# A change to a kernel

A Trainium2 kernel in raw Bass. Each change is traced through the code before it is run; then its result is given, and at the end why.

## The inputs

From the reference program:

~~~python
kernel_name = 'mk_vit_tower_cls_d1_tok_img512_r4_f68a9a'
~~~

The reference program's inputs, by name, type and shape:

~~~text
x: float32 [8, 32, 32, 29]
cls_tok: float32 [1, 1, 128]
L0_tok_W: float32 [29, 128]
L0_attn_qkv_w: float32 [384, 128]
L0_attn_qkv_b: float32 [384]
L0_attn_out_w: float32 [128, 128]
L0_attn_out_b: float32 [128]
L0_ffn_ln1_g: float32 [128]
L0_ffn_ln1_b: float32 [128]
L0_ffn_wq: float32 [128, 128]
L0_ffn_wk: float32 [128, 128]
L0_ffn_wv: float32 [128, 128]
L0_ffn_wo: float32 [128, 128]
L0_ffn_ln2_g: float32 [128]
L0_ffn_ln2_b: float32 [128]
L0_ffn_wr: float32 [128, 64]
L0_ffn_w1: float32 [64, 128, 512]
L0_ffn_b1: float32 [64, 512]
L0_ffn_w2: float32 [64, 512, 128]
L0_ffn_b2: float32 [64, 128]
~~~

## The kernel

This version passes the check below. Parts that the changes do not touch are left out, as marked.

~~~python
from contextlib import ExitStack
import numpy as np
import concourse.bass as bass
from concourse import mybir
ALU = mybir.AluOpType
ACT = mybir.ActivationFunctionType
AX_X = mybir.AxisListType.X
F32 = mybir.dt.float32
F32R = mybir.dt.float32r
BF16 = mybir.dt.bfloat16
I32 = mybir.dt.int32
U32 = mybir.dt.uint32
P = 128
D = 128
H = 8
C = D // H
B = 8
S = 1024
NC = S // P
NT = NC + 1
F_IN = 29
E = 64
F = 512
FC = F // P
TOPK = 2
CAP = 2 * (B * (S + 1) * TOPK // E)
SLOTS = E * CAP
SC = CAP // P
EPS = 1e-5
SCALE = 1.0 / C ** 0.5
RSQRT_GUESS = 0x5F3759DF
OUT_OF_BOUNDS = float(1 << 20)
HALF = 64
GRP = 3 * C
def build(nc, x, cls_tok, pe, tokW, wq1, wk1, wv1, bq1, bk1, bv1, wo1, bo1,
# ... lines 36 to 38 left out
    with ctx:
        def sb(name, shape, dt=F32):
            return ctx.enter_context(nc.sbuf_tensor(name, shape, dt))
        def psum(name, shape):
            return ctx.enter_context(nc.psum_tensor(name, shape, F32))
        def sem(name):
            return ctx.enter_context(nc.semaphore(name))
        slots_in = nc.dram_tensor("slots_in", [SLOTS, D], F32).ap()
        slots_out = nc.dram_tensor("slots_out", [SLOTS, D], F32).ap()
# ... lines 48 to 68 left out
        c2 = sb("c2", [P, D])
        wrt = sb("wrt", [P, E])
        b1t = sb("b1t", [P, FC, E])
        clst = sb("clst", [P, D])
        res = sb("res", [P, B, NT, D])
        gidx = sb("gidx", [P, B, NT, TOPK], U32)
        gate = sb("gate", [P, B, NT, TOPK])
        xT = sb("xT", [F_IN, S])
        hb = sb("hb", [P, NT, D])
        G = sb("G", [P, NT, D])
        N = sb("N", [P, NT, D])
        st = sb("st", [P, NT, 6])
        sm = sb("sm", [P, 8, NT])
        smi = sb("smi", [P, NT], I32)
        nT = sb("nT", [P, NT, P])
        qh = sb("qh", [P, S], F32R)
        ql = sb("ql", [P, S], F32R)
        kh = sb("kh", [P, S], F32R)
        kl = sb("kl", [P, S], F32R)
        qst = sb("qst", [P, H // 2, S], F32R)
        kst = sb("kst", [P, H // 2, S], F32R)
        vt = sb("vt", [P, NC, H, 32])
        vcb = sb("vcb", [P, D])
        qkc = sb("qkc", [P, 2])
        bd = sb("bd", [P, 2, H])
        bdh = sb("bdh", [P, 2, H], F32R)
        bdl = sb("bdl", [P, 2, H], F32R)
        mxu = sb("mxu", [P, H, NC, 3])
        mr = sb("mr", [P, H, NC], F32R)
        mT = sb("mT", [NC, 2, P], F32R)
        pck = sb("pck", [P, H, NC])
        pr = sb("pr", [P, 4, S])
        avs = sb("avs", [P, 2, 256])
        U = sb("U", [P, NC, H, C])
        Ut = sb("Ut", [P, NC, H, C])
        den = sb("den", [P, NC, H])
        ctxT = sb("ctxT", [P, NT, P])
        csc = sb("csc", [H, 8])
        pc = sb("pc", [H, S])
        pcT = sb("pcT", [P, NC, H])
        cm = sb("cm", [H, D])
        x2 = sb("x2", [P, NT, D])
        lg = sb("lg", [P, NT, E])
# ... lines 112 to 122 left out
        zeros = N[:, 0:SC, :]
        w1t = [nT[:, 0:4, :].rearrange("p c s -> p (c s)"), nT[:, 4:8, :].rearrange("p c s -> p (c s)")]
        w2t = [ctxT[:, 0:4, :], ctxT[:, 4:8, :]]
        xin = [N[:, 0:4, :], N[:, 4:8, :]]
# ... lines 127 to 130 left out
        yout = [hb[:, 0:4, :], hb[:, 4:8, :]]
        rows = [N, G, x2, nT]
        fin = [hb, ctxT]
        tick = sb("tick", [P, 1])
        gi = sb("gi", [P, 2, NT, TOPK], U32)
        gg = sb("gg", [P, 2, NT, TOPK])
        psS = psum("psS", [P, 2, S])
        psM = psum("psM", [P, 2, 512])
        psV = psum("psV", [P, 512])
        psX = psum("psX", [P, 512])
        m8 = psM[:, :, :].rearrange("p i (c d) -> p (i c) d", d=D)
        xc = psX[:, 0:1]
        xq, xk = psX[:, 2:3], psX[:, 3:4]
        xcc = psX[0:H, 4:5]
        xct = psX[:, 6:7]
        xpt = psX[:, 64:64 + NC * H]
        xvc = psX[:, 128:256]
        xck = psX[:, 256:256 + NC * H]
        xo = psX[0:H, 256:384]
        xm = psX[0:NC, 384:512]
        xav = psX[:, 128:384]
        xpr = psX[0:1, 384:512]
        xn9 = psX[:, 0:128]
        xlg = psX[:, 128:128 + E]
        xps = psX[:, 256:256 + E]
        names = """const clear cls init zeroed x emb embr chain n nt nT q k v hi qkl vt bd stk ckp ck cqp cm ce ctp
            ct co cmk ccp cc p1 p1u mr mtp mT mrow0 mrow1 p2 exp av avs avt u pd pe ctx cxp cxT o or x2 x2p x2T
            lgp oh pos rr gd ge sidx scat
            wa0 wa1 wb0 wb1 bb0 bb1 xi0 xi1 tp xt hp gl yp yo yst0 yst1 done
            tick gi ga0 ga1 fin out0 out1 outf x2f ysf""".split()
        s = {n: sem("s_" + n) for n in names}
        CHAIN = 142
        CONSTS = 26
        STK = 16 * 6 * H
        U_HEAD = 2 * NC
        T_ATT = H * NC
        block = ctx.enter_context(nc.Block())
        @block.sync
        def _(sp):
            loads = [(ident[:, :], ident_d), (headmask[:, :], headmask_d), (headmaskT[:, :], headmaskT_d),
                     (iota1[:, :], iota_d), (valid[:, :], valid_d), (pe_t[:, :, :], pe), (tokw[:, :], tokW),
                     (wq[:, 0, :], wq1), (wk[:, 0, :], wk1), (wv[:, 0, :], wv1), (wo[:, 0, :], wo1),
                     (wq[:, 1, :], wq2), (wk[:, 1, :], wk2), (wv[:, 1, :], wv2), (wo[:, 1, :], wo2),
                     (bq[:, :], bq1), (bk[:, :], bk1), (bv[:, :], bv1.broadcast_to([P, D])),
                     (bo[:, :], bo1.broadcast_to([P, D])), (g1[:, :], ln1g), (c1[:, :], ln1b),
                     (g2[:, :], ln2g.broadcast_to([P, D])), (c2[:, :], ln2b.broadcast_to([P, D])),
                     (wrt[:, :], wr), (lower[:, :], lower_d), (b1t[:, :, :], b1)]
            assert len(loads) == CONSTS
            for dst, src in loads:
                sp.dma_start(dst, src).then_inc(s["const"], 16)
            sp.wait_ge(s["clear"], 1)
            sp.dma_start(clst[0:1, :], cls_tok).then_inc(s["cls"], 16)
            for e in range(E):
                sp.dma_start(slots_in[e * CAP:(e + 1) * CAP, :].rearrange("(p c) d -> p (c d)", p=P),
                             zeros).then_inc(s["zeroed"], 16)
            sp.wait_ge(s["init"], 1)
            with sp.Fori(0, B) as b:
                sp.wait_ge(s["emb"], b + 1)
                sp.dma_start(xT[:, :], x[:, bass.ds(b * S, S)]).then_inc(s["x"], 16)
                for a in range(2):
                    J = 2 * b + a
                    for src, dst, parts, ready, n in ((qh, qst, (0, 1), "hi", 1), (ql, qst, (2,), "qkl", 1),
                                                      (kh, kst, (0, 2), "hi", 2), (kl, kst, (1,), "qkl", 2)):
                        sp.wait_ge(s[ready], 2 * J + n)
                        for h in range(H):
                            for r in parts:
                                p0 = HALF * (h % 2) + C * r
                                sp.dma_start(dst[p0:p0 + C, h // 2, :].bitcast(F32),
                                             src[C * h:C * h + C, :].bitcast(F32)).then_inc(s["stk"], 16)
                    for h in range(H):
                        sp.wait_ge(s["mT"], J * H + h + 1)
                        p0 = HALF * (h % 2) + GRP
                        sp.dma_start(qst[p0:p0 + 1, h // 2, :].bitcast(F32),
                                     mT[:, h % 2, :].bitcast(F32)).then_inc(s["mrow%d" % (h % 2)], 16)
            sp.wait_ge(s["rr"], B + 1)
            sp.wait_ge(s["scat"], 16 * B * NT * TOPK)
            with sp.Fori(0, E // 2) as g:
                for i in range(2):
                    e = 2 * g + i
                    sp.wait_ge(s["tp"], e + 1)
                    sp.dma_start(xin[i], slots_in[bass.ds(e * CAP, CAP), :].rearrange("(c p) d -> p c d", p=P)
                                 ).then_inc(s["xi%d" % i], 16)
                    sp.wait_ge(s["hp"], FC * (e + 1))
                    sp.dma_start(w1t[i], w1[bass.ds(e * D, D), :]).then_inc(s["wa%d" % i], 16)
                for i in range(2):
                    e = 2 * g + i
                    sp.wait_ge(s["yp"], e + 1)
                    sp.wait_ge(s["yo"], e + 1)
                    sp.dma_start(w2t[i], w2[bass.ds(e * P, P), :].rearrange("p (f d) -> p f d", d=D)).then_inc(
                        s["wb%d" % i], 16)
                    sp.dma_start(b2t[i], b2[bass.ds(e, 1), :].broadcast_to([P, D])).then_inc(s["bb%d" % i], 16)
            sp.sem_inc(s["outf"], 2)
            with sp.Fori(0, B // 2) as g:
                for i in range(2):
                    b = 2 * g + i
                    sp.wait_ge(s["fin"], b + 3)
                    sp.dma_start(out[bass.ds(b, 1), 1:S + 1, :].rearrange("o (c p) d -> p (o c) d", p=P),
                                 fin[i][:, 1:NT, :]).then_inc(s["out%d" % i], 16)
                    sp.dma_start(out[bass.ds(b, 1), 0, :], fin[i][0:1, 0, :]).then_inc(s["out%d" % i], 16)
                for i in range(2):
                    sp.wait_ge(s["out%d" % i], 32 * g + 32)
                    sp.sem_inc(s["outf"], 1)
            for i in range(2):
                sp.wait_ge(s["out%d" % i], 32 * (B // 2))
        @block.tensor
        def _(pe_):
            pe_.wait_ge(s["const"], 16 * CONSTS)
            pe_.wait_ge(s["init"], 1)
            pe_.sem_inc(s["emb"], 1)
            with pe_.Fori(0, B) as b:
                pe_.wait_ge(s["x"], 16 * b + 16)
                pe_.wait_ge(s["rr"], b + 1)
                for c in range(NC):
                    mm = pe_.matmul(m8[:, c, :], xT[:, c * P:(c + 1) * P], tokw[:, :], start=True, stop=True)
                mm.then_inc(s["emb"], 1)
                for a in range(2):
                    J = 2 * b + a
                    pe_.wait_ge(s["n"], J + 1)
                    for c in range(NC):
                        pe_.transpose(psS[:, 0, c * P:(c + 1) * P], N[:, 1 + c, :], ident[:, :])
                    pe_.transpose(xc, N[0:1, 0, :], ident[0:1, 0:1]).then_inc(s["nt"], 1)
                    pe_.wait_ge(s["nT"], J + 1)
                    for ws, col, half, done in ((wq, xq, 1, "q"), (wk, xk, 0, "k")):
                        pe_.matmul(col, ws[:, a, :], nT[:, 0, 0:1], start=True, stop=True)
                        for i in range(2):
                            mm = pe_.matmul(psS[:, half, 512 * i:512 * i + 512], ws[:, a, :],
                                            nT[:, 1 + 4 * i:5 + 4 * i, :].rearrange("p c s -> p (c s)"),
                                            start=True, stop=True)
                        mm.then_inc(s[done], 1)
                    if a == 0:
                        pe_.wait_ge(s["embr"], b + 1)
                    for c in range(NC):
                        pe_.matmul(m8[:, c, :], nT[:, 1 + c, :], wv[:, a, :], start=True, stop=True)
                    pe_.wait_ge(s["bd"], J + 1)
                    pe_.matmul(xvc, nT[:, 0, 0:1].broadcast_to([P, P]), wv[:, a, :], start=True,
                               stop=True).then_inc(s["v"], 1)
                    pe_.wait_ge(s["vt"], J + 1)
                    pe_.wait_ge(s["hi"], 2 * J + 2)
                    pe_.wait_ge(s["qkl"], 2 * J + 2)
                    for c in range(NC):
                        o = xck[:, c * H:(c + 1) * H]
# ... lines 272 to 274 left out
                        mm = pe_.matmul(o, ql[:, cs], bdh[:, 1, :], start=False, stop=True)
                    mm.then_inc(s["ckp"], 1)
                    for i in range(2):
                        cs = slice(512 * i, 512 * i + 512)
                        o = psM[0:H, i, :]
                        pe_.matmul(o, bdh[:, 0, :], kh[:, cs], start=True, stop=False)
                        pe_.matmul(o, bdh[:, 0, :], kl[:, cs], start=False, stop=False)
                        pe_.matmul(o, bdl[:, 0, :], kh[:, cs], start=False, stop=True)
                    pe_.wait_ge(s["ck"], J + 1)
                    pe_.matmul(xcc, bd[:, 0, :], qkc[:, 1:2], start=True, stop=True).then_inc(s["cqp"], 1)
                    pe_.wait_ge(s["ce"], J + 1)
                    for c in range(NC):
                        mm = pe_.matmul(xpt[:, c * H:(c + 1) * H], pc[:, c * P:(c + 1) * P], ident[0:H, 0:H],
                                        start=True, stop=True)
                    mm.then_inc(s["ctp"], 1)
                    pe_.wait_ge(s["ct"], J + 1)
                    for c in range(NC):
                        mm = pe_.matmul(xo, pcT[:, c, :], vt[:, c, :, 0:C], start=(c == 0), stop=(c == NC - 1))
                    mm.then_inc(s["co"], 1)
                    pe_.wait_ge(s["cmk"], J + 1)
                    pe_.matmul(xct, cm[:, :], ones_f[0:H, :], start=True, stop=True).then_inc(s["ccp"], 1)
                    pe_.wait_ge(s["cc"], J + 1)
                    pe_.wait_ge(s["stk"], STK * (J + 1))
                    def maxima(h, c):
                        p0 = HALF * (h % 2)
                        for i in range(2):
                            u = U_HEAD * h + 2 * c + i
                            if u >= 2:
                                pe_.wait_ge(s["p1u"], J * (U_HEAD * H) + u - 1)
                            pe_.matmul(psM[:, i, :], qst[p0:p0 + GRP, h // 2, c * P:(c + 1) * P],
                                       kst[p0:p0 + GRP, h // 2, 512 * i:512 * i + 512],
                                       start=True, stop=True).then_inc(s["p1"], 1)
                    def turn_maxima(h):
                        pe_.wait_ge(s["mr"], J * H + h + 1)
                        if h >= 3:
                            pe_.wait_ge(s["u"], J * H + h - 2)
                        pe_.transpose(xm, mr[:, h, :].bitcast(F32), ident[:, :]).then_inc(s["mtp"], 1)
                    def scores(h, c):
                        p0 = HALF * (h % 2)
                        t = NC * h + c
                        if c == 0:
                            pe_.wait_ge(s["mrow%d" % (h % 2)], 16 * (J * (H // 2) + h // 2 + 1))
                        if t >= 2:
                            pe_.wait_ge(s["exp"], J * T_ATT + t - 1)
                        for i in range(2):
                            mm = pe_.matmul(psS[:, t % 2, 512 * i:512 * i + 512],
                                            kst[p0:p0 + GRP + 1, h // 2, c * P:(c + 1) * P],
                                            qst[p0:p0 + GRP + 1, h // 2, 512 * i:512 * i + 512],
                                            start=True, stop=True)
                        mm.then_inc(s["p2"], 1)
                    def values(h, c):
                        t = NC * h + c
                        pe_.wait_ge(s["exp"], J * T_ATT + t + 1)
                        if c == 0 and h >= 1:
                            pe_.wait_ge(s["avs"], J * H + h)
                        for j in range(4):
                            mm = pe_.matmul(psV[32 * j:32 * j + 32, 0:256], vt[:, c, h, :],
                                            pr[:, t % 4, 256 * j:256 * j + 256],
                                            start=(c == 0), stop=(c == NC - 1))
                        mm.then_inc(s["av"], 1)
                    def turn_values(h):
                        pe_.wait_ge(s["avs"], J * H + h + 1)
                        if h + 2 < H:
                            pe_.wait_ge(s["mT"], J * H + h + 3)
                        elif h == H - 1:
                            pe_.wait_ge(s["u"], J * H + h)
                        pe_.transpose(xav[:, 0:P], avs[:, h % 2, 0:P], ident[:, :])
                        pe_.transpose(xav[:, P:2 * P], avs[:, h % 2, P:2 * P], ident[:, :]).then_inc(s["avt"], 1)
                    for c in range(NC):
                        maxima(0, c)
                    turn_maxima(0)
                    for c in range(NC):
                        maxima(1, c)
                    for h in range(H):
                        for c in range(NC):
                            if h + 2 < H:
                                maxima(h + 2, c)
                            scores(h, c)
                            if c >= 1:
                                values(h, c - 1)
                            elif h >= 1:
                                values(h - 1, NC - 1)
                            if c == 1 and h + 1 < H:
                                turn_maxima(h + 1)
                            if c == 3 and h >= 1:
                                turn_values(h - 1)
                    values(H - 1, NC - 1)
                    turn_values(H - 1)
                    pe_.wait_ge(s["ctx"], J + 1)
                    for c in range(NC):
                        mm = pe_.transpose(psS[:, 0, c * P:(c + 1) * P],
                                           U[:, c, :, :].rearrange("p h c -> p (h c)"), ident[:, :])
                    mm.then_inc(s["cxp"], 1)
                    pe_.wait_ge(s["cxT"], J + 1)
                    pe_.matmul(xpr, ctxT[:, 0, 0:1], wo[:, a, :], start=True, stop=True)
                    for c in range(NC):
                        mm = pe_.matmul(m8[:, c, :], ctxT[:, 1 + c, :], wo[:, a, :], start=True, stop=True)
                    mm.then_inc(s["o"], 1)
                pe_.wait_ge(s["x2"], b + 1)
                pe_.transpose(xn9, x2[:, 0, :], ident[:, :])
                for c in range(NC):
                    mm = pe_.transpose(psS[:, 1, c * P:(c + 1) * P], x2[:, 1 + c, :], ident[:, :])
                mm.then_inc(s["x2p"], 1)
                pe_.wait_ge(s["x2T"], b + 1)
                pe_.matmul(xlg, nT[:, 0, :], wrt[:, :], start=True, stop=True)
                for c in range(NC):
                    mm = pe_.matmul(psM[:, 0, c * E:(c + 1) * E], nT[:, 1 + c, :], wrt[:, :], start=True, stop=True)
                mm.then_inc(s["lgp"], 1)
                pe_.wait_ge(s["oh"], b + 1)
                for c in range(NT):
                    o = xps if c == 0 else psM[:, 1, (c - 1) * E:c * E]
                    pe_.matmul(o, lower[:, :], ohs[:, c, :], start=True, stop=False)
                    mm = pe_.matmul(o, ones_bf[:, :], run[:, c, :], start=False, stop=True)
# ... lines 388 to 392 left out
            def turn_slots(e, g, i):
                pe_.wait_ge(s["xi%d" % i], 16 * g + 16)
                pe_.wait_ge(s["xt"], e + 1)
                for c in range(SC):
                    mm = pe_.transpose(psX[:, c * P:(c + 1) * P], xin[i][:, c, :], ident[:, :])
                mm.then_inc(s["tp"], 1)
            def up(e, g, i):
                pe_.wait_ge(s["xt"], e + 2)
                pe_.wait_ge(s["wa%d" % i], 16 * g + 16)
                for f in range(FC):
                    pe_.wait_ge(s["gl"], FC * e + f + 1)
                    pe_.matmul(psS[:, f // 2, 512 * (f % 2):512 * (f % 2) + 512], w1t[i][:, f:F:FC], xinT[i],
                               start=True, stop=True).then_inc(s["hp"], 1)
            def down(e, g, i):
                pe_.wait_ge(s["gl"], FC * (e + 2))
                pe_.wait_ge(s["wb%d" % i], 16 * g + 16)
                pe_.wait_ge(s["yo"], e + 1)
                for c in range(SC):
                    for f in range(FC):
                        mm = pe_.matmul(psM[:, i, c * P:(c + 1) * P], hid[i][:, f, c * P:(c + 1) * P],
                                        w2t[i][:, f, :], start=(f == 0), stop=(f == FC - 1))
                mm.then_inc(s["yp"], 1)
# ... lines 415 to 422 left out
        def _(act):
            act.wait_ge(s["const"], 16 * CONSTS)
            with act.Fori(0, B) as b:
                for a in range(2):
                    J = 2 * b + a
                    act.wait_ge(s["nt"], J + 1)
                    for dst, src in ((nT[:, 0, 0:1], xc), (nT[:, 1:NT, :].rearrange("p c s -> p (c s)"), psS[:, 0, :])):
                        if a == 0:
                            ins = act.activation(dst, src, ACT.Copy)
                        else:
                            ins = act.activation(dst, src, ACT.Identity, bias=c1[:, 0:1], scale=g1[:, 0:1])
                    ins.then_inc(s["nT"], 1)
                    act.wait_ge(s["q"], J + 1)
                    act.activation(qh[:, :], psS[:, 1, :], ACT.Identity,
                                   bias=bq[:, 0:1] if a == 0 else 0.0).then_inc(s["hi"], 1)
                    act.wait_ge(s["k"], J + 1)
                    act.activation(kh[:, :], psS[:, 0, :], ACT.Identity,
                                   bias=bk[:, 0:1] if a == 0 else 0.0).then_inc(s["hi"], 1)
                    act.wait_ge(s["cm"], J + 1)
                    act.activation(csc[:, 4:5], csc[:, 0:1], ACT.Exp, bias=csc[:, 2:3], scale=SCALE)
                    act.activation(pc[:, :], psM[0:H, :, :].rearrange("h i s -> h (i s)"), ACT.Exp,
                                   bias=csc[:, 2:3], scale=SCALE, accum_out=csc[:, 3:4]).then_inc(s["ce"], 1)
                    for t in range(T_ATT):
                        act.wait_ge(s["p2"], J * T_ATT + t + 1)
                        if t >= 4:
                            act.wait_ge(s["av"], J * T_ATT + t - 3)
                        act.activation(pr[:, t % 4, :], psS[:, t % 2, :], ACT.Exp, scale=SCALE).then_inc(s["exp"], 1)
                    act.wait_ge(s["pd"], J + 1)
                    act.activation(pck[:, :, :], pck[:, :, :], ACT.Exp, scale=SCALE).then_inc(s["pe"], 1)
                    act.wait_ge(s["cxp"], J + 1)
                    act.activation(ctxT[:, 1:NT, :].rearrange("p c s -> p (c s)"), psS[:, 0, :],
                                   ACT.Copy).then_inc(s["cxT"], 1)
                act.wait_ge(s["x2p"], b + 1)
                act.activation(nT[:, 0, :], xn9, ACT.Copy)
                act.activation(nT[:, 1:NT, :].rearrange("p c s -> p (c s)"), psS[:, 1, :],
                               ACT.Copy).then_inc(s["x2T"], 1)
                act.wait_ge(s["gd"], b + 1)
                act.activation(rt[:, 1, :], rt[:, 0, :], ACT.Exp).then_inc(s["ge"], 1)
            act.sem_inc(s["gl"], FC)
            with act.Fori(0, E // 2) as g:
                for i in range(2):
                    e = 2 * g + i
                    act.wait_ge(s["yp"], e + 1)
                    for f in range(FC):
                        act.wait_ge(s["hp"], FC * (e + 2) + f + 1)
                        act.activation(hid[i][:, f, :], psS[:, f // 2, 512 * (f % 2):512 * (f % 2) + 512],
                                       ACT.Gelu_apprx_tanh, bias=b1t[:, f, bass.ds(e, 1)]).then_inc(s["gl"], 1)
        @block.vector
        def _(dve):
            linked = [0, 0]
            def link(ins):
                linked[0] += 1
                ins.then_inc(s["chain"], 1)
                dve.wait_ge(s["chain"], linked[1] + linked[0])
            def norm(src, dst):
                for c in range(NT):
                    ins = dve.bn_stats(st[:, c, :], src[:, c, :])
# ... lines 480 to 489 left out
                link(dve.tensor_scalar(v[4].bitcast(I32), smi[:, :], -1.0, float(RSQRT_GUESS), ALU.mult, ALU.add))
                for _ in range(4):
                    link(dve.tensor_tensor(v[5], v[4], v[4], ALU.mult))
                    link(dve.tensor_tensor(v[7], v[5], v[2], ALU.mult))
                    link(dve.tensor_scalar(v[5], v[7], -0.5, 1.5, ALU.mult, ALU.add))
                    link(dve.tensor_tensor(v[4], v[4], v[5], ALU.mult))
                for c in range(NT):
                    ins = dve.tensor_scalar(dst[:, c, :], src[:, c, :], sm[:, 6, c:c + 1], sm[:, 4, c:c + 1],
                                            ALU.subtract, ALU.mult)
                return ins
            dve.memset(N[:, :, :], 0.0)
            dve.memset(clst[:, :], 0.0).then_inc(s["clear"], 1)
            dve.memset(ones_bf[:, :], 1.0)
            dve.memset(ones_f[:, :], 1.0)
            dve.memset(run[:, :, :], 0.0)
            dve.memset(vt[:, :, :, :], 0.0).then_inc(s["clear"], 1)
            dve.wait_ge(s["clear"], 2)
            dve.memset(vt[:, :, :, C:C + 1], 1.0)
            dve.memset(nT[:, 0, :], 0.0)
            dve.memset(ctxT[:, 0, :], 0.0)
            dve.memset(kst[:, :, :].bitcast(F32), -1.0).then_inc(s["init"], 1)
            dve.wait_ge(s["const"], 16 * CONSTS)
            dve.wait_ge(s["cls"], 16)
            dve.wait_ge(s["zeroed"], 16 * E)
            dve.sem_inc(s["rr"], 1)
            with dve.Fori(0, B) as b:
                linked[0], linked[1] = 0, b * CHAIN
                dve.wait_ge(s["emb"], b + 2)
                dve.tensor_copy(hb[:, 0, :], clst[:, :])
                link(dve.tensor_tensor(hb[:, 1:NT, :], m8, pe_t[:, :, :], ALU.add))
                dve.sem_inc(s["embr"], 1)
                for a in range(2):
                    J = 2 * b + a
                    if a == 0:
                        norm(hb, N).then_inc(s["n"], 1)
                        dve.wait_ge(s["n"], J + 1)
                        link(dve.tensor_tensor(hb[:, :, :], hb[:, :, :],
                                               bo[:, :].unsqueeze(1).broadcast_to([P, NT, D]), ALU.add))
                    else:
                        link(norm(hb, G))
                        norm(G, N).then_inc(s["n"], 1)
                    dve.wait_ge(s["q"], J + 1)
                    dve.wait_ge(s["hi"], 2 * J + 1)
                    dve.scalar_tensor_tensor(ql[:, :], psS[:, 1, :], bq[:, 0:1] if a == 0 else 0.0,
                                             qh[:, :].bitcast(F32), ALU.add, ALU.subtract).then_inc(s["qkl"], 1)
                    dve.wait_ge(s["k"], J + 1)
                    dve.tensor_scalar(qkc[:, 0:1], xq, bq[:, 0:1] if a == 0 else 0.0, None, ALU.add)
                    link(dve.tensor_scalar(qkc[:, 1:2], xk, bk[:, 0:1] if a == 0 else 0.0, None, ALU.add))
                    dve.tensor_scalar(bd[:, 0, :], headmask[:, :], qkc[:, 0:1], None, ALU.mult)
                    link(dve.tensor_scalar(bd[:, 1, :], headmask[:, :], qkc[:, 1:2], None, ALU.mult))
                    link(dve.tensor_copy(bdh[:, :, :], bd[:, :, :]))
                    dve.tensor_tensor(bdl[:, :, :], bd[:, :, :], bdh[:, :, :].bitcast(F32),
                                      ALU.subtract).then_inc(s["bd"], 1)
                    dve.wait_ge(s["hi"], 2 * J + 2)
                    dve.scalar_tensor_tensor(kl[:, :], psS[:, 0, :], bk[:, 0:1] if a == 0 else 0.0,
                                             kh[:, :].bitcast(F32), ALU.add, ALU.subtract).then_inc(s["qkl"], 1)
                    dve.wait_ge(s["v"], J + 1)
                    mv4 = m8.rearrange("p c (h e) -> p c h e", h=H)
                    if a == 0:
                        dve.tensor_tensor(vcb[:, :], xvc, bv[:, :], ALU.add)
                        for c in range(NC):
                            ins = dve.tensor_tensor(vt[:, c, :, 0:C], mv4[:, c], bv[:, :].rearrange(
                                "p (h e) -> p h e", h=H), ALU.add)
                    else:
                        dve.tensor_copy(vcb[:, :], xvc)
                        ins = dve.tensor_copy(vt[:, :, :, 0:C], mv4)
                    ins.then_inc(s["vt"], 1)
                    dve.wait_ge(s["ckp"], J + 1)
                    dve.tensor_copy(mxu[:, :, :, 2], xck.rearrange("p (c h) -> p h c", h=H)).then_inc(s["ck"], 1)
                    dve.wait_ge(s["cqp"], J + 1)
                    dve.tensor_copy(csc[:, 0:1], xcc)
                    link(dve.tensor_reduce(csc[:, 1:2], psM[0:H, :, :].rearrange("h i s -> h (i s)"), AX_X, ALU.max))
                    link(dve.tensor_tensor(csc[:, 5:6], csc[:, 1:2], csc[:, 0:1], ALU.max))
                    dve.tensor_scalar(csc[:, 2:3], csc[:, 5:6], -SCALE, None, ALU.mult).then_inc(s["cm"], 1)
                    dve.wait_ge(s["ce"], J + 1)
                    link(dve.tensor_tensor(csc[:, 6:7], csc[:, 3:4], csc[:, 4:5], ALU.add))
                    dve.reciprocal(csc[:, 7:8], csc[:, 6:7])
                    dve.wait_ge(s["ctp"], J + 1)
                    dve.tensor_copy(pcT[:, :, :], xpt.rearrange("p (c h) -> p c h", h=H)).then_inc(s["ct"], 1)
                    dve.wait_ge(s["co"], J + 1)
                    link(dve.scalar_tensor_tensor(cm[:, :], vcb[0:H, :], csc[:, 4:5], xo, ALU.mult, ALU.add))
                    dve.scalar_tensor_tensor(cm[:, :], cm[:, :], csc[:, 7:8], headmaskT[:, :], ALU.mult,
                                             ALU.mult).then_inc(s["cmk"], 1)
                    dve.wait_ge(s["ccp"], J + 1)
                    dve.tensor_copy(ctxT[:, 0, 0:1], xct).then_inc(s["cc"], 1)
                    def maxima(h, c):
                        for i in range(2):
                            u = U_HEAD * h + 2 * c + i
                            dve.wait_ge(s["p1"], J * (U_HEAD * H) + u + 1)
                            ins = dve.tensor_reduce(mxu[:, h, c, i:i + 1], psM[:, i, :], AX_X, ALU.max)
                            ins.then_inc(s["p1u"], 1)
                        if c == NC - 1:
                            dve.wait_ge(s["p1u"], J * (U_HEAD * H) + u + 1)
                            dve.tensor_reduce(mr[:, h, :], mxu[:, h, :, :], AX_X, ALU.max).then_inc(s["mr"], 1)
                    def turn_maxima(h):
                        dve.wait_ge(s["mtp"], J * H + h + 1)
                        if h >= 2:
                            dve.wait_ge(s["mrow%d" % (h % 2)], 16 * (J * (H // 2) + h // 2))
                        dve.tensor_copy(mT[:, h % 2, :], xm).then_inc(s["mT"], 1)
                    def take_values(h):
                        dve.wait_ge(s["av"], J * T_ATT + NC * (h + 1))
                        dve.tensor_copy(avs[:, h % 2, :], psV[:, 0:256]).then_inc(s["avs"], 1)
                    def split_values(h):
                        dve.wait_ge(s["avt"], J * H + h + 1)
                        v4 = xav.rearrange("p (i j e) -> p j i e", i=2, j=4)
                        dve.tensor_copy(U[:, :, h, :].rearrange("p (j i) e -> p j i e", i=2), v4[:, :, :, 0:C])
                        dve.tensor_copy(den[:, :, h].rearrange("p (j i) -> p j i", i=2),
                                        v4[:, :, :, C]).then_inc(s["u"], 1)
                    for c in range(NC):
                        maxima(0, c)
                    turn_maxima(0)
                    for c in range(NC):
                        maxima(1, c)
                    for h in range(H):
                        for c in range(NC):
                            if h + 2 < H:
                                maxima(h + 2, c)
                            if c == 1 and h + 1 < H:
                                turn_maxima(h + 1)
                            if c == 0 and h >= 1:
                                take_values(h - 1)
                            if c == 3 and h >= 1:
                                split_values(h - 1)
                    take_values(H - 1)
                    dve.tensor_tensor(pck[:, :, :], mxu[:, :, :, 2], mr[:, :, :].bitcast(F32),
                                      ALU.subtract).then_inc(s["pd"], 1)
                    split_values(H - 1)
                    dve.wait_ge(s["pe"], J + 1)
                    dve.wait_ge(s["u"], J * H + H)
                    dve.tensor_tensor(den[:, :, :], den[:, :, :], pck[:, :, :].rearrange("p h c -> p c h"), ALU.add)
                    for c in range(NC):
                        ins = dve.tensor_tensor(Ut[:, c, :, :], vcb[:, :].rearrange("p (h e) -> p h e", h=H),
                                                pck[:, :, c].unsqueeze(2).broadcast_to([P, H, C]), ALU.mult)
                    link(ins)
                    dve.tensor_tensor(U[:, :, :, :], U[:, :, :, :], Ut[:, :, :, :], ALU.add)
                    link(dve.reciprocal(den[:, :, :], den[:, :, :]))
                    dve.tensor_tensor(U[:, :, :, :].rearrange("p c h e -> p (c h) e"),
                                      U[:, :, :, :].rearrange("p c h e -> p (c h) e"),
                                      den[:, :, :].rearrange("p c h -> p (c h)").unsqueeze(2).broadcast_to(
                                          [P, NC * H, C]), ALU.mult).then_inc(s["ctx"], 1)
                    dve.wait_ge(s["o"], J + 1)
                    t = hb if a == 0 else G
                    dve.tensor_tensor(t[0:1, 0, :], xpr, t[0:1, 0, :], ALU.add)
                    link(dve.tensor_tensor(t[:, 1:NT, :], m8, t[:, 1:NT, :], ALU.add))
# ... lines 634 to 642 left out
                dve.tensor_copy(lg[:, 0, :], xlg)
                link(dve.tensor_copy(lg[:, 1:NT, :], psM[:, 0, :].rearrange("p (c e) -> p c e", e=E)))
                dve.tensor_copy(run[:, 0, :], run[:, NT, :])
                for c in range(NT):
# ... lines 647 to 664 left out
                dve.tensor_copy(pos[:, 0, :], xps)
                link(dve.tensor_copy(pos[:, 1:NT, :], psM[:, 1, :].rearrange("p (c e) -> p c e", e=E)))
                dve.sem_inc(s["rr"], 1)
                for k in range(TOPK):
# ... lines 669 to 699 left out
            with dve.Fori(0, E // 2) as g:
# ... lines 701 to 705 left out
                for i in range(2):
# ... lines 707 to 709 left out
                    dve.wait_ge(s["ysf"], e + 1)
                    dve.tensor_tensor(yout[i], psM[:, i, :].rearrange("p (c d) -> p c d", d=D),
                                      b2t[i].unsqueeze(1).broadcast_to([P, SC, D]), ALU.add).then_inc(s["yo"], 1)
            dve.sem_inc(s["fin"], 2)
# ... lines 714 to 738 left out
        def _(pool):
            pool.wait_ge(s["zeroed"], 16 * E)
            pool.memset(tick[:, :], 0.0).then_inc(s["tick"], 1)
            pool.wait_ge(s["tick"], 1)
            pool.sem_inc(s["x2f"], 1)
            pool.sem_inc(s["ysf"], 2)
            last_slot = pool.to_reg(SLOTS - 1)
            with pool.Fori(0, B) as b:
                pool.wait_ge(s["sidx"], b + 1)
                pool.wait_ge(s["tick"], b + 1)
                pool.tensor_tensor(tick[:, :], tick[:, :], tick[:, :], ALU.mult).then_inc(s["tick"], 1)
                for c in range(NT):
                    for k in range(TOPK):
                        pool.indirect_dma_start(
                            out=slots_in, out_offset=bass.IndirectOffsetOnAxis(ap=sidx[:, c, k:k + 1], axis=0),
                            in_=x2[:, c, :], in_offset=None, bounds_check=last_slot,
                            oob_is_err=False).then_inc(s["scat"], 16)
                pool.wait_ge(s["scat"], 16 * NT * TOPK * b + 16 * NT * TOPK)
                pool.sem_inc(s["x2f"], 1)
            with pool.Fori(0, E // 2) as g:
                for i in range(2):
                    e = 2 * g + i
                    pool.wait_ge(s["yo"], e + 3)
                    pool.dma_start(slots_out[bass.ds(e * CAP, CAP), :].rearrange("(c p) d -> p c d", p=P),
                                   yout[i]).then_inc(s["yst%d" % i], 16)
                for i in range(2):
                    pool.wait_ge(s["yst%d" % i], 16 * g + 16)
                    pool.sem_inc(s["ysf"], 1)
            pool.wait_ge(s["yst0"], 16 * (E // 2))
            pool.wait_ge(s["yst1"], 16 * (E // 2))
            with pool.Fori(0, B // 2) as g:
                for i in range(2):
                    b = 2 * g + i
                    pool.wait_ge(s["gi"], b + 1)
                    pool.wait_ge(s["fin"], 2 * g + 2)
                    pool.wait_ge(s["tick"], B + 1 + b)
                    pool.tensor_tensor(tick[:, :], tick[:, :], tick[:, :], ALU.mult).then_inc(s["tick"], 1)
                    for c in range(NT):
                        for k in range(TOPK):
                            pool.indirect_dma_start(
                                out=rows[2 * i + k][:, c, :], out_offset=None, in_=slots_out,
                                in_offset=bass.IndirectOffsetOnAxis(ap=gi[:, i, c, k:k + 1], axis=0),
                                bounds_check=last_slot, oob_is_err=False).then_inc(s["ga%d" % i], 16)
def position_encoding():
    import math
    position = np.arange(2 * S, dtype=np.float32)[:, None]
    div_term = np.exp(np.arange(0, D, 2, dtype=np.float32) * (-math.log(10000.0) / D))
    pe = np.zeros((2 * S, D), dtype=np.float32)
    pe[:, 0::2] = np.sin(position * div_term)
    pe[:, 1::2] = np.cos(position * div_term)
    return pe[:S]
def kernel(**inputs):
# ... lines 791 to 794 left out
    def row(a):
        return a.reshape(1, -1)
    def col(a):
        return a.reshape(-1, 1)
    wqkv = i["L0_attn_qkv_w"].reshape(H, 3, C, D)
    bqkv = i["L0_attn_qkv_b"].reshape(H, 3, C)
    arrays = {
# ... lines 802 to 820 left out
        "iota_d": np.tile(np.arange(1, E + 1, dtype=np.float32), (P, 1)),
# ... lines 822 to 825 left out
    for name, a in arrays.items():
        a = np.ascontiguousarray(a)
        named["in_" + name] = a
        args[name] = nc.dram_tensor("in_" + name, a.shape, mybir.dt.from_np(a.dtype), kind="ExternalInput").ap()
    args["out"] = nc.dram_tensor("out_0", (B, S + 1, D), F32, kind="ExternalOutput").ap()
# ... lines 831 to 834 left out
~~~

## The check

Each version is built for the chip and then run in the instruction-level simulator with its race detector on. The run must end, and the outputs must be finite and agree with the reference within bounds. A version can fail by a data race, a semaphore race, a deadlock, NaN or inf, wrong values, a read of memory that it has not written, or a refusal by the build. The simulator fills memory that was never written with NaN and refuses most reads of bytes that still belong to an earlier tile. The race detector takes semaphore waits and drains, with what follows from them, as order. Queue order serves between TensorE's matmuls and transposes, except in the row-tile case below; on another engine it does not order a compute instruction's write after an earlier compute instruction's read, whatever the distance. It also counts as data races, when nothing orders them, two engines on one PSUM bank and 32-partition quadrant, reads included; two matmuls from different row tiles of one tiling mode into one bank and quadrant; and two Pool instructions in which different Q7 cores both read or both write the same 16 partitions, the cores being counted from each operand's start partition. A wait on an engine's compute instruction covers its earlier compute instructions. Most reads of SBUF or PSUM bytes last written under another tensor's name are refused, padding included.

## Change 1, to the kernel above

~~~diff
--- before.py
+++ after.py
@@ -86,7 +86,8 @@
         kh = sb("kh", [P, S], F32R)
         kl = sb("kl", [P, S], F32R)
         qst = sb("qst", [P, H // 2, S], F32R)
-        kst = sb("kst", [P, H // 2, S], F32R)
+        kst = sb("kst", [P, H, S], F32R)
+        zrow = sb("zrow", [4 * NC, P])
         vt = sb("vt", [P, NC, H, 32])
         vcb = sb("vcb", [P, D])
         qkc = sb("qkc", [P, 2])
@@ -153,7 +154,7 @@
         xn9 = psX[:, 0:128]
         xlg = psX[:, 128:128 + E]
         xps = psX[:, 256:256 + E]
-        names = """const clear cls init zeroed x emb embr chain n nt nT q k v hi qkl vt bd stk ckp ck cqp cm ce ctp
+        names = """const clear minus cls init zeroed x emb embr chain n nt nT q k v hi qkl vt bd stk ckp ck cqp cm ce ctp
             ct co cmk ccp cc p1 p1u mr mtp mT mrow0 mrow1 p2 exp av avs avt u pd pe ctx cxp cxT o or x2 x2p x2T
             lgp oh pos rr gd ge sidx scat
             wa0 wa1 wb0 wb1 bb0 bb1 xi0 xi1 tp xt hp gl yp yo yst0 yst1 done
@@ -161,7 +162,7 @@
         s = {n: sem("s_" + n) for n in names}
         CHAIN = 142
         CONSTS = 26
-        STK = 16 * 6 * H
+        STK = 16 * (6 * H + 2)
         U_HEAD = 2 * NC
         T_ATT = H * NC
         block = ctx.enter_context(nc.Block())
@@ -184,18 +185,24 @@
                 sp.dma_start(slots_in[e * CAP:(e + 1) * CAP, :].rearrange("(p c) d -> p (c d)", p=P),
                              zeros).then_inc(s["zeroed"], 16)
             sp.wait_ge(s["init"], 1)
+            for h in range(H):
+                p0 = HALF * (h % 2) + GRP
+                sp.dma_start(kst[p0:p0 + 1, h, :].bitcast(F32), mT[:, 0, :].bitcast(F32)).then_inc(s["minus"], 16)
             with sp.Fori(0, B) as b:
                 sp.wait_ge(s["emb"], b + 1)
                 sp.dma_start(xT[:, :], x[:, bass.ds(b * S, S)]).then_inc(s["x"], 16)
                 for a in range(2):
                     J = 2 * b + a
+                    sp.wait_ge(s["hi"], 2 * J + 1)
+                    for p0 in (GRP, HALF + GRP):
+                        sp.dma_start(qst[p0:p0 + 1, :, :].bitcast(F32), zrow[:, :]).then_inc(s["stk"], 16)
                     for src, dst, parts, ready, n in ((qh, qst, (0, 1), "hi", 1), (ql, qst, (2,), "qkl", 1),
                                                       (kh, kst, (0, 2), "hi", 2), (kl, kst, (1,), "qkl", 2)):
                         sp.wait_ge(s[ready], 2 * J + n)
                         for h in range(H):
                             for r in parts:
                                 p0 = HALF * (h % 2) + C * r
-                                sp.dma_start(dst[p0:p0 + C, h // 2, :].bitcast(F32),
+                                sp.dma_start(dst[p0:p0 + C, h if dst is kst else h // 2, :].bitcast(F32),
                                              src[C * h:C * h + C, :].bitcast(F32)).then_inc(s["stk"], 16)
                     for h in range(H):
                         sp.wait_ge(s["mT"], J * H + h + 1)
@@ -236,6 +243,7 @@
         def _(pe_):
             pe_.wait_ge(s["const"], 16 * CONSTS)
             pe_.wait_ge(s["init"], 1)
+            pe_.wait_ge(s["minus"], 16 * H)
             pe_.sem_inc(s["emb"], 1)
             with pe_.Fori(0, B) as b:
                 pe_.wait_ge(s["x"], 16 * b + 16)
@@ -296,13 +304,12 @@
                     pe_.wait_ge(s["cc"], J + 1)
                     pe_.wait_ge(s["stk"], STK * (J + 1))
                     def maxima(h, c):
-                        p0 = HALF * (h % 2)
                         for i in range(2):
                             u = U_HEAD * h + 2 * c + i
                             if u >= 2:
                                 pe_.wait_ge(s["p1u"], J * (U_HEAD * H) + u - 1)
-                            pe_.matmul(psM[:, i, :], qst[p0:p0 + GRP, h // 2, c * P:(c + 1) * P],
-                                       kst[p0:p0 + GRP, h // 2, 512 * i:512 * i + 512],
+                            pe_.matmul(psM[:, i, :], qst[:, h // 2, c * P:(c + 1) * P],
+                                       kst[:, h, 512 * i:512 * i + 512],
                                        start=True, stop=True).then_inc(s["p1"], 1)
                     def turn_maxima(h):
                         pe_.wait_ge(s["mr"], J * H + h + 1)
@@ -310,7 +317,6 @@
                             pe_.wait_ge(s["u"], J * H + h - 2)
                         pe_.transpose(xm, mr[:, h, :].bitcast(F32), ident[:, :]).then_inc(s["mtp"], 1)
                     def scores(h, c):
-                        p0 = HALF * (h % 2)
                         t = NC * h + c
                         if c == 0:
                             pe_.wait_ge(s["mrow%d" % (h % 2)], 16 * (J * (H // 2) + h // 2 + 1))
@@ -318,8 +324,8 @@
                             pe_.wait_ge(s["exp"], J * T_ATT + t - 1)
                         for i in range(2):
                             mm = pe_.matmul(psS[:, t % 2, 512 * i:512 * i + 512],
-                                            kst[p0:p0 + GRP + 1, h // 2, c * P:(c + 1) * P],
-                                            qst[p0:p0 + GRP + 1, h // 2, 512 * i:512 * i + 512],
+                                            kst[:, h, c * P:(c + 1) * P],
+                                            qst[:, h // 2, 512 * i:512 * i + 512],
                                             start=True, stop=True)
                         mm.then_inc(s["p2"], 1)
                     def values(h, c):
@@ -507,9 +513,13 @@
             dve.memset(vt[:, :, :, C:C + 1], 1.0)
             dve.memset(nT[:, 0, :], 0.0)
             dve.memset(ctxT[:, 0, :], 0.0)
-            dve.memset(kst[:, :, :].bitcast(F32), -1.0).then_inc(s["init"], 1)
+            dve.memset(zrow[:, :], 0.0)
+            dve.memset(mT[:, :, :].bitcast(F32), -1.0)
+            dve.memset(qst[:, :, :].bitcast(F32), 0.0)
+            dve.memset(kst[:, :, :].bitcast(F32), 0.0).then_inc(s["init"], 1)
             dve.wait_ge(s["const"], 16 * CONSTS)
             dve.wait_ge(s["cls"], 16)
+            dve.wait_ge(s["minus"], 16 * H)
             dve.wait_ge(s["zeroed"], 16 * E)
             dve.sem_inc(s["rr"], 1)
             with dve.Fori(0, B) as b:
~~~

### Trace

1. The diff, hunk by hunk.
 - `kst` grows from `[P, H // 2, S]` to `[P, H, S]` (16384 to 32768 bytes a partition); new `zrow` `[32, 128]` (512 bytes).
 - New semaphore `minus`; `STK` goes from 16·48 = 768 to 16·50 = 800.
 - SP prologue: eight DMAs copy `mT[:, 0, :]` to rows 48 or 112 of `kst[:, h]`, on `minus`.
 - SP loop: two DMAs from `zrow` to rows 48 and 112 of `qst`, on `stk`, after `hi` 2J+1; the stack DMAs index `kst` by h.
 - PE: a wait on `minus` ≥ 128; `maxima` and `scores` contract over all 128 partitions of `qst[:, h // 2]` and `kst[:, h]`.
 - DVE: memsets of `zrow`, `mT`, `qst`, `kst`; a wait on `minus`.

2. Space. Does +16 KiB + 512 bytes still fit? The printed tensors, with the change, come to about 184 KB a partition; the limit is about 208 KiB. The constants (lines 48 to 68) and the routing buffers (lines 112 to 122) are left out, so the total cannot be formed. From the loads the constants are around 12 KB. Nothing printed shows an overflow.

3. Prologue. Who writes `mT` and `kst` before the DMAs read or overwrite them? DVE memsets `zrow`, `mT`, `qst`, and last `kst` with `.then_inc(s["init"], 1)`. SP does `sp.wait_ge(s["init"], 1)`, and a wait on an engine's compute instruction covers its earlier compute instructions. The source is 8×128 = 1024 floats and the destination 1×1024; the old mrow DMA has the same pair of shapes. Later DVE rewrites `mT` in `turn_maxima(0)`; `dve.wait_ge(s["minus"], 16 * H)` stands before the loop, so the eight reads are over. PE waits for the same 128, the full total, so partial DMA increments cannot mislead either waiter. Closed.

4. Arithmetic of the new contraction. For head h, `kst[:, h]` holds rows p0..p0+47 of keys, −1 at row p0+48, and zero elsewhere. Every row of `qst` was memset or stacked, so no NaN meets the zeros. For h=0, rows 64 to 127 of `kst[:, 0]` are zero, so head 1's queries contribute 0. In `maxima(h)`, row p0+48 of `qst` must be 0 for h itself; in `scores(h)` it must be the maximum. The values come out right provided head h's own row is 0 in the first and the maximum in the second.

5. The zero rows. `zrow` is 32×128 = 4096 floats, and the destination 1×4×1024 = 4096. Could the DMA at J=1 overwrite a row that `scores` of J=0 still reads? It waits for `hi` ≥ 3, which ACT gives after `q` ≥ 2, which PE gives on a matmul queued after every score of J=0. Could it cross the earlier mrow DMAs? PE waited for `mrow` before those scores. Inside one J, the first mrow DMA needs `mT`, hence `mr`, hence maxima, which PE starts only after `stk` ≥ 800(J+1). Increments per J: 2 + 8·2 + 8 + 8·2 + 8 = 50 DMAs, 800. The constant agrees. Closed.

6. The stack DMAs. `dst[p0:p0 + C, h if dst is kst else h // 2, :]` keeps a separate slot per head for keys. Rows 0–47 or 64–111 are written, and row p0+48 keeps its −1 across J. Overwriting `kst` at J+1 waits for `hi` 2(J+1)+2, after the old readers in PE's queue. Closed.

7. The widened read against the mrow DMAs. Formerly `maxima(1, c)` read `qst[64:112, 0, ...]`. Now it reads `qst[:, h // 2, c * P:(c + 1) * P]` with h=1, that is partitions 0 to 127 of slot 0, row 48 included. Question: what writes row 48 of slot 0, and when? SP at h=0: `sp.wait_ge(s["mT"], J * H + h + 1)`, i.e. mT ≥ 1 at J=0, then `sp.dma_start(qst[p0:p0 + 1, h // 2, :]...` with p0 = 48, slot 0, all 1024 columns.

8. The order between them. PE's queue: `maxima(0, 0..7)`, `turn_maxima(0)` (increments `mtp`), then `maxima(1, 0..7)`. DVE: eight `maxima(0, c)`, then `turn_maxima(0)`, which waits for `mtp` ≥ 1, copies and increments `mT` to 1, and only then `maxima(1, 0)`. So SP is released when PE has finished the transpose and is at the start of `maxima(1)`. The DMA's only wait is mT ≥ 1, which implies nothing about the sixteen matmuls of `maxima(1)`.

9. Does PE wait for the DMA instead? The only such wait is `pe_.wait_ge(s["mrow%d" % (h % 2)], ...)` in `scores(0, 0)`, after all of `maxima(1)`. The waits inside `maxima(1, c)` are on `p1u` (u − 1, for u from 16 to 31), raised by DVE reductions. For u=18, p1u ≥ 17 proves that a DVE reduction after the `mT` copy has run, not that the DMA has landed. Neither side orders the other: a DMA write and a matmul read of `qst` row 48, slot 0, are unordered. The product is with a zero of `kst[48, 1]`, so values would not show it, but the accesses overlap.

10. The same in `scores`. `scores(0, c)` now reads row 112 of slot 0. At h=0, c=1 PE queues `turn_maxima(1)`; DVE copies `mT` for head 1, and SP writes `qst[112, 0, :]` on `mrow1`. PE's matmuls of `scores(0, 2..7)` read that row with no wait on `mrow1` until `scores(1, 0)`. That is a second unordered pair, and it recurs for each even head. Odd heads' maxima, h=3, 5 and 7, repeat step 7 against the row of heads 2, 4 and 6.

11. Legality. Operands start at partition 0 with K = 128, and moving operands are 512 wide; the outputs are one bank each as before. The full-array tile matches other PE work, so no row-tile collision in `psM` or `psS` is added. `zrow` and `mT` are SBUF tensors under their own names when read. Closed.

12. Weighing. No deadlock shows: `minus` is fed by DMAs that need only `init`, and DVE gives `init` before it waits on `minus`. Space cannot be totalled and stays a small doubt. The fault met first is at J=0: head 0's mrow DMA into row 48 against `maxima(1, c)`, unordered on every schedule by the printed waits. The forecast is a data race in SBUF on `qst`.

Verdict before the run: it fails with a data race (chance of passing: 4 in 100).

### Result

The version failed with a data race.

~~~text
RaceCondition: Single-core race (core 0)
WRITE(qst) without proper synchronization with prior op READ(qst) which is PE instruction #99, but this WRITE is only synchronized with PE instructions through #97. The current op is SDMA packets on HWDGE queue of SP (qSPDynamicHW) engines 0,1,2,3,4,5,6,7 (#150 on engine 0).
Prior Instruction I-668 :  PE Matmult wait:S[s_p1u]>=R[PE_tmp_665] out=[dt.float32@psM_set+512:[[1024, 128], [1, 512]]] in=[dt.float32r@kst_set+1536:[[8192, 128], [1, 512]], dt.float32r@qst_set:[[4096, 128], [1, 128]]] start_tensor_calc=True stop_tensor_calc=True tile_size=(128, 128) tile_position=(0, 0)  update:S[s_p1]++1
Current Instruction I-234 :  SP DMACopy wait:S[s_mT]>=R[SP_tmp_231] out=[dt.float32@qst_set+196608:[[4096, 1], [128, 8], [1, 128]]] in=[dt.float32@mT_set:[[256, 8], [1, 1], [1, 128]]] queue=qSPDynamicHW mode=Copy oob_is_err=True cce_op=AluOpType.bypass single_packet=False ant_dge_precooked=False  update:S[s_mrow0]+=16
~~~

## Trying a fix

Step 7 found this, with step 8: I-234 is head 0's `mrow0` write of `qst` row 48; PE #99, I-668, is `maxima(1, 0)` at i=1, reading partitions 0 to 127. The repair tried here holds each row write behind the pair's other readers, step 10's scores included.

~~~diff
--- before.py
+++ after.py
@@ -207,4 +207,8 @@
                     for h in range(H):
                         sp.wait_ge(s["mT"], J * H + h + 1)
+                        if h % 2 == 0:
+                            sp.wait_ge(s["mr"], J * H + h + 2)
+                        else:
+                            sp.wait_ge(s["exp"], J * T_ATT + NC * h)
                         p0 = HALF * (h % 2) + GRP
                         sp.dma_start(qst[p0:p0 + 1, h // 2, :].bitcast(F32),
~~~

For even h, `mr` at h + 2 follows every `maxima(h + 1, c)`; for odd h, `exp` at NC·h follows all scores of head h − 1. Both precede the `scores(h, 0)` wait on `mrow`, and their producers need no later row, so no deadlock appears. No space or DMA count changes. The remaining risk is a second fault in the new prologue or in left-out lines, which the first stop may have hidden. Chance of passing: 86 in 100.

The patched version passed the check.

The run confirms that both waits build, do not deadlock and leave the values right in the simulator; the patched version was not run on a chip. This cures the race and keeps the change. No run tested the `exp` branch alone. It gives up an overlap: an odd head's row DMA now follows the previous head's scores and exps, where a wait on `p2` for the same count would already cover the reads.

## Why change 1 failed

The rule is the check's: a DMA write after an engine's read needs a chain of semaphore waits or explicit drains from that read. Before the change none was needed between the two heads of a slot: `qst[p0:p0 + GRP, ...]` kept head 1's maxima on rows 64 to 111, and its scores stopped at row 112.

On a chip, by the code, the overlapped row meets zeros of `kst[48, 1]`, old and new values being finite, so the product should stay zero: checker only, not run.

The trace in hindsight. The forecast before the first run was right. Steps 7 to 9 decided it: they name the writer, the readers and the missing wait. The increment recount holds (50 DMAs, 800), and so does the 184 KB sum of printed tensors. Step 2 rested on left-out lines, with the constants guessed at around 12 KB; the run reached the simulator, so that doubt is settled. Step 10's second overlap, row 112 against `scores(0, 2..7)`, is not named by the message. In the patched version the `exp` wait orders that write behind the scores of the even head.

To carry over. When a matmul is widened to take in partitions that a zero block makes harmless, list every write of those partitions, by DMA or by engine, and check that each is ordered against the wider read, since a zero factor protects the value only while the other factor is finite, and never the access.
